# A change to a kernel

A Trainium2 kernel in Tile for eight cores. Each change is traced through the code before it is run; then its result is given, and at the end why.

## The inputs

From the reference program:

~~~python
kernel_name = 'mk_decoder_postln_d1_seqx_r4_506d6e'
~~~

The reference program's inputs, by name, type and shape, before any split over the cores:

~~~text
x: bfloat16 [32, 128, 256]
ctx_1024: bfloat16 [32, 128, 256]
L0_attn_W_xproj: bfloat16 [96, 256]
L0_attn_W_dt: bfloat16 [256, 64]
L0_attn_b_dt: bfloat16 [256]
L0_attn_A_log: bfloat16 [256, 16]
L0_xattn_Wq: bfloat16 [256, 256]
L0_xattn_Wk: bfloat16 [256, 256]
L0_xattn_Wv: bfloat16 [256, 256]
L0_xattn_Wo: bfloat16 [256, 256]
L0_xattn_ln_gamma: bfloat16 [256]
L0_xattn_ln_beta: bfloat16 [256]
L0_ffn_Wg: bfloat16 [256, 8]
L0_ffn_W1: bfloat16 [8, 256, 1024]
L0_ffn_b1: bfloat16 [8, 1024]
L0_ffn_W2: bfloat16 [8, 1024, 256]
L0_ffn_b2: bfloat16 [8, 256]
~~~

## The kernel

This version passes the check below.

~~~python
import contextlib
import itertools
import concourse.bass as bass
import concourse.tile as tile
from concourse import mybir
BF = mybir.dt.bfloat16
F32 = mybir.dt.float32
ALU = mybir.AluOpType
ACT = mybir.ActivationFunctionType
AX = mybir.AxisListType
ALL = ("core_a", "core_b", "hbm")
GROUPS = [list(range(8))]
P = 128
NB = 4
D = 256
NS = 16
NH = 16
NE = 8
FF = 1024
KTOP = 1024
EPS = 1e-5
def input_shard_spec():
    return {
        "x": (ALL, None, None),
        "ctx_1024": (ALL, None, None),
    }
def kernel(tc: tile.TileContext, ins: dict, outs: list) -> None:
    nc = tc.nc
    with contextlib.ExitStack() as st:
        build(tc, nc, ins, outs[0], st)
def build(tc, nc, ins, out, st):
    ET = mybir.EngineType
    pid = nc.sync.partition_id()
    pid_v = nc.vector.partition_id()
    pid_g = nc.gpsimd.partition_id()
    cp = st.enter_context(tc.sbuf_pool(name="const", bufs=1))
    wp = st.enter_context(tc.sbuf_pool(name="work", bufs=2))
    sp = st.enter_context(tc.sbuf_pool(name="small", bufs=4))
    dp = st.enter_context(tc.tile_pool(name="dram", bufs=1, space=bass.MemoryType.DRAM))
    ps = st.enter_context(tc.psum_pool(name="ps", bufs=2))
    man = contextlib.ExitStack()
    man.enter_context(tc.manual_schedule(engines={ET.PE, ET.Activation, ET.DVE, ET.Pool, ET.SP}))
    def psum_dbx():
        return ps.tile([P, 512], F32, name="dbx", tag="big", bufs=6)
    def psum_y():
        return ps.tile([P, 256], F32, name="yacc", tag="yacc", bufs=1)
    def psum_big():
        return ps.tile([P, 512], F32, name="big", tag="big", bufs=6)
    def psum_sm(shape, dt=F32):
        return ps.tile(shape, dt, name="sm", tag="sm", bufs=1)
    ones = cp.tile([P, P], BF, name="ones")
    nc.vector.memset(ones[:], 1.0)
    ident = cp.tile([P, P], BF, name="ident")
    nc.gpsimd.affine_select(
        out=ident[:], in_=ones[:], compare_op=ALU.is_equal, fill=0.0, base=0, pattern=[[-1, P]], channel_multiplier=1
    )
    def transpose(dst, src, n):
        nc.tensor.transpose(dst, src, ident[0:n, 0:n])
    warm = ps.tile([P, P], F32, name="warm", tag="yacc", bufs=1)
    for _ in range(28):
        nc.tensor.matmul(warm[:], ones[:], ones[:], start=True, stop=True)
    x_g = [cp.tile([P, 2, D], BF, name=f"x_sb{g}") for g in range(2)]
    x_sb = [x_g[b // 2][:, b % 2] for b in range(NB)]
    xr = ins["x"][:].rearrange("b t d -> t b d")
    wx_n = cp.tile([96, D], BF, name="wx_n")
    nc.scalar.dma_start(out=wx_n[:], in_=ins["L0_attn_W_xproj"][:])
    nc.sync.dma_start(out=x_g[0][:], in_=xr[:, 0:2])
    wdt_n = cp.tile([P, 2, 64], BF, name="wdt_n")
    nc.scalar.dma_start(out=wdt_n[:], in_=ins["L0_attn_W_dt"][:].rearrange("(k p) r -> p k r", p=P))
    alog = cp.tile([P, 2, NS], BF, name="alog")
    nc.sync.dma_start(out=alog[:], in_=ins["L0_attn_A_log"][:].rearrange("(k p) n -> p k n", p=P))
    vec_n = cp.tile([6, P], BF, name="vec_n")
    nc.scalar.dma_start(out=vec_n[0:2, :], in_=ins["L0_attn_b_dt"][:].rearrange("(k p) -> k p", p=P))
    nc.scalar.dma_start(out=vec_n[2:4, :], in_=ins["L0_xattn_ln_gamma"][:].rearrange("(k p) -> k p", p=P))
    nc.scalar.dma_start(out=vec_n[4:6, :], in_=ins["L0_xattn_ln_beta"][:].rearrange("(k p) -> k p", p=P))
    nc.sync.dma_start(out=x_g[1][:], in_=xr[:, 2:4])
    c_sb = cp.tile([P, NB, D], BF, name="c_sb")
    nc.sync.dma_start(out=c_sb[:], in_=ins["ctx_1024"][:].rearrange("b t d -> t b d"))
    w_n = {}
    for nm in ("Wk", "Wv", "Wq", "Wo"):
        w_n[nm] = cp.tile([P, 2, D], BF, name="n_" + nm)
    def load_w(nm):
        nc.sync.dma_start(out=w_n[nm][:], in_=ins["L0_xattn_" + nm][:].rearrange("(k p) d -> p k d", p=P))
    negA = cp.tile([P, 2, NS], F32, name="negA")
    nc.scalar.activation(negA[:], alog[:], ACT.Exp)
    wxT = cp.tile([P, 2, 96], BF, name="wxT")
    t = psum_sm([P, 2, 96], BF)
    for k in range(2):
        transpose(t[:, k], wx_n[:, k * P : (k + 1) * P], 96)
    nc.vector.tensor_copy(wxT[:], t[:])
    xT = cp.tile([P, 2, NB, P], BF, name="xT")
    for g in range(2):
        t = psum_big()[:].bitcast(BF).rearrange("p (k b l) -> p k b l", k=4, b=2)[:, 0:2]
        for bb in range(2):
            for k in range(2):
                transpose(t[:, k, bb], x_sb[2 * g + bb][:, k * P : (k + 1) * P], P)
        nc.vector.tensor_copy(xT[:, :, 2 * g : 2 * g + 2], t)
    wdtT = cp.tile([64, 2, P], BF, name="wdtT")
    t = psum_sm([64, 2, P], BF)
    for k in range(2):
        transpose(t[:, k], wdt_n[:, k, :], P)
    nc.vector.tensor_copy(wdtT[:], t[:])
    vT_ps = psum_sm([P, 6], BF)
    transpose(vT_ps[:], vec_n[:], 6)
    vT = cp.tile([P, 6], F32, name="vT")
    nc.vector.tensor_copy(vT[:], vT_ps[:])
    xTf = xT[:].rearrange("p k b l -> p k (b l)")
    dtl = cp.tile([64, NB * P], BF, name="dtl")
    pl = psum_big()
    for k in range(2):
        nc.tensor.matmul(pl[0:64, :], wxT[:, k, 0:64], xTf[:, k, :], start=(k == 0), stop=(k == 1))
    nc.vector.tensor_copy(dtl[:], pl[0:64, :])
    pz = [psum_dbx(), psum_dbx()]
    delta_t = [cp.tile([P, NB, P], BF, name=f"delta{dt}") for dt in range(2)]
    delta = [[delta_t[dt][:, 2 * g : 2 * g + 2] for dt in range(2)] for g in range(2)]
    for dt in range(2):
        nc.tensor.matmul(pz[dt][:], wdtT[:, dt, :], dtl[:], start=True, stop=True)
        nc.scalar.activation(
            delta_t[dt][:].rearrange("p b l -> p (b l)"), pz[dt][:], ACT.Softplus, bias=vT[:, dt : dt + 1]
        )
    nc.scalar.preload_act_table_set("natural_log_exp_and_others")
    def act_e(*args, **kw):
        return nc.scalar.activation(*args, **kw).ins
    pb = psum_sm([P, NB, NS])
    for b in range(NB):
        for k in range(2):
            nc.tensor.matmul(pb[:, b, :], xT[:, k, b], wxT[:, k, 64:80], start=(k == 0), stop=(k == 1))
    b_tok = cp.tile([P, NB, NS], BF, name="b_tok")
    nc.vector.tensor_copy(b_tok[:], pb[:])
    pc = psum_big()
    for k in range(2):
        nc.tensor.matmul(pc[0:16, :], wxT[:, k, 80:96], xTf[:, k, :], start=(k == 0), stop=(k == 1))
    cT = cp.tile([16, NB, P], BF, name="cT")
    nc.vector.tensor_copy(cT[:].rearrange("n b l -> n (b l)"), pc[0:16, :])
    u = [cp.tile([P, D], BF, name=f"u{b}") for b in range(NB)]
    c_dram = dp.tile([NB, NS, P], BF, name="c_dram")
    bdiag = [[None] * 4 for _ in range(NB)]
    def make_u(b):
        t = psum_sm([P, D], BF)
        for dt in range(2):
            transpose(t[:, dt * P : (dt + 1) * P], delta[b // 2][dt][:, b % 2, :], P)
        nc.vector.tensor_tensor(u[b][:], t[:], x_sb[b], ALU.mult)
    def make_bdiag(b, c, eng):
        bd = wp.tile([P, 4, P], BF, name="bdiag", tag="bdiag", bufs=8)
        bsrc = b_tok[:, b, c * 4 : c * 4 + 4].unsqueeze(2).to_broadcast([P, 4, P])
        if eng is nc.gpsimd:
            nc.gpsimd.affine_select(
                out=bd[:], in_=bsrc, compare_op=ALU.is_equal, fill=0.0, base=0, pattern=[[0, 4], [-1, P]], channel_multiplier=1
            )
        else:
            eng.tensor_tensor(bd[:], ident[:].unsqueeze(1).to_broadcast([P, 4, P]), bsrc, ALU.mult)
        bdiag[b][c] = bd
    a_t = {}
    def make_a_tile(g, dt, c):
        a = cp.tile([P, 2, 4, P], BF, name="a", tag=f"a{dt}{c}")
        nc.gpsimd.memset(a[:, :, :, 0:1], 0.0)
        a_t[g, dt, c] = a
    def exp_a(g, dt, n):
        act_e(
            a_t[g, dt, n // 4][:, :, n % 4, 1:P],
            delta[g][dt][:, :, 1:P],
            ACT.Exp,
            scale=negA[:, dt, n : n + 1],
        )
    for dt in range(2):
        for c in range(4):
            make_a_tile(0, dt, c)
    nc.vector.tensor_scalar(negA[:], negA[:], -1.0, None, ALU.mult)
    make_u(0)
    make_bdiag(0, 0, nc.vector)
    for c in range(1, 4):
        make_bdiag(0, c, nc.gpsimd)
    for n in range(4):
        exp_a(0, 0, n)
    for b in range(1, NB):
        make_u(b)
    c_bc = []
    def load_cbc(b):
        cb = cp.tile([P, NS * P], BF, name="c_bc", tag="cbc", bufs=2)
        nc.sync.dma_start(
            out=cb[:], in_=c_dram[b].rearrange("n l -> (n l)").unsqueeze(0).to_broadcast([P, NS * P])
        )
        c_bc.append(cb)
    nc.sync.dma_start(out=c_dram[:].rearrange("b n l -> n b l"), in_=cT[:])
    load_w("Wk")
    load_cbc(0)
    load_w("Wv")
    load_w("Wq")
    load_cbc(1)
    load_w("Wo")
    wg = cp.tile([P, 2, NE], BF, name="wg")
    nc.sync.dma_start(out=wg[:], in_=ins["L0_ffn_Wg"][:].rearrange("(k p) e -> p k e", p=P))
    wgc = cp.tile([P, 2, 1], BF, name="wgc")
    nc.sync.dma_start(
        out=wgc[:], in_=ins["L0_ffn_Wg"][:].rearrange("(k p) e -> p k e", p=P)[:, :, bass.ds(pid, 1)]
    )
    b1_n = cp.tile([64, P], BF, name="b1_n")
    nc.sync.dma_start(out=b1_n[:], in_=ins["L0_ffn_b1"][:].rearrange("e (f p) -> (e f) p", p=P))
    b2_sb = cp.tile([NE, D], BF, name="b2_sb")
    nc.sync.dma_start(out=b2_sb[:], in_=ins["L0_ffn_b2"][:])
    w1a = cp.tile([P, NE, 2, FF], BF, name="w1a")
    w2a = cp.tile([P, NE, 8, D], BF, name="w2a")
    w1 = [w1a[:, e] for e in range(NE)]
    w2 = [w2a[:, e] for e in range(NE)]
    for e in range(NE):
        nc.sync.dma_start(out=w1[e], in_=ins["L0_ffn_W1"][e].rearrange("(k p) f -> p k f", p=P))
        nc.sync.dma_start(out=w2[e], in_=ins["L0_ffn_W2"][e].rearrange("(k p) d -> p k d", p=P))
        if e == 3:
            load_cbc(2)
    load_cbc(3)
    hm = cp.tile([P, 8], BF, name="hm")
    nc.gpsimd.affine_select(
        out=hm[:], in_=ones[:, 0:8], compare_op=ALU.is_ge, fill=0.0, base=0, pattern=[[-16, 8]], channel_multiplier=1
    )
    nc.gpsimd.affine_select(
        out=hm[:], in_=hm[:], compare_op=ALU.is_ge, fill=0.0, base=15, pattern=[[16, 8]], channel_multiplier=-1
    )
    qsc = cp.tile([P, 4], F32, name="qsc")
    nc.gpsimd.tensor_scalar(qsc[:], vT[:, 2:6], 0.25, None, ALU.mult)
    iota_p = cp.tile([P, 1], F32, name="iota_p")
    nc.gpsimd.iota(iota_p[:], pattern=[[0, 1]], base=0, channel_multiplier=1, allow_small_or_imprecise_dtypes=True)
    nhalf = cp.tile([P, 1], F32, name="nhalf")
    nc.gpsimd.memset(nhalf[:], -0.5)
    eps_t = cp.tile([P, 1], F32, name="eps_t")
    nc.gpsimd.memset(eps_t[:], EPS)
    last_exp = [None]
    def ln_stats(src, late=False):
        stt = sp.tile([P, 6], F32, name="bnst")
        nc.vector.bn_stats(stt[:], src)
        mv = sp.tile([P, 2], F32, name="bnmv")
        nc.vector.bn_aggr(mv[:], stt[:])
        rs = sp.tile([P, 2], F32, name="rstd")
        if late:
            nc.gpsimd.tensor_scalar(rs[:, 1:2], mv[:, 1:2], EPS, None, ALU.add)
            nc.gpsimd.tensor_tensor(rs[:, 0:1], rs[:, 1:2], nhalf[:], ALU.pow)
        else:
            act_e(rs[:, 1:2], mv[:, 1:2], ACT.Ln, bias=eps_t[:])
            last_exp[0] = act_e(rs[:, 0:1], rs[:, 1:2], ACT.Exp, scale=-0.5)
        return mv, rs
    def ln_nmr(mr):
        mv, rs = mr
        nm = sp.tile([P, 2], F32, name="nm")
        nc.scalar.activation(nm[:, 1:2], mv[:, 0:1], ACT.Copy, scale=-1.0)
        nc.scalar.activation(nm[:, 0:1], nm[:, 1:2], ACT.Copy, scale=rs[:, 0:1])
        return nm
    def ln_apply_act(dst, src, mr, nm):
        nc.scalar.activation(dst, src, ACT.Identity, scale=mr[1][:, 0:1], bias=nm[:, 0:1])
    def ln_apply(dst, src, mr):
        mv, rs = mr
        nc.vector.tensor_scalar(dst, src, mv[:, 0:1], rs[:, 0:1], ALU.subtract, ALU.mult)
    wT = {}
    def make_wT(nm):
        wT[nm] = cp.tile([P, 2, D], BF, name="T_" + nm)
        t = psum_big()[:].bitcast(BF).rearrange("p (k d) -> p k d", k=4)[:, 0:2]
        for ki in range(2):
            for ko in range(2):
                transpose(t[:, ki, ko * P : (ko + 1) * P], w_n[nm][:, ko, ki * P : (ki + 1) * P], P)
        nc.vector.tensor_copy(wT[nm][:], t)
    kmask = {}
    v_aug = {}
    def kv(b):
        t = psum_sm([P, 2, P], BF)
        for k in range(2):
            transpose(t[:, k], c_sb[:, b, k * P : (k + 1) * P], P)
        cTb = wp.tile([P, 2, P], BF, name="cTb")
        nc.scalar.copy(cTb[:], t[:])
        yield
        pk = psum_big()
        for k in range(2):
            nc.tensor.matmul(pk[:, 0:D], cTb[:, k], wT["Wk"][:, k], start=(k == 0), stop=(k == 1))
        for k in range(2):
            nc.tensor.matmul(pk[:, D : 2 * D], cTb[:, k], wT["Wv"][:, k], start=(k == 0), stop=(k == 1))
        yield
        mr = ln_stats(pk[:, 0:D], late=(b == 3))
        nm = ln_nmr(mr) if b == 2 else None
        va = cp.tile([P, NH, 17], BF, name=f"vaug{b}")
        nc.gpsimd.memset(va[:, :, 16:17], 1.0)
        vcopy = nc.vector.tensor_copy if b < 2 else nc.scalar.copy
        vcopy(va[:, :, 0:16], pk[:, D : 2 * D].rearrange("p (h d) -> p h d", h=NH))
        v_aug[b] = va
        yield
        kn = wp.tile([P, D], BF, name="kn")
        if b == 2:
            ln_apply_act(kn[:], pk[:, 0:D], mr, nm)
        else:
            ln_apply(kn[:], pk[:, 0:D], mr)
        t = psum_sm([P, 2, P], BF)
        for k in range(2):
            transpose(t[:, k], kn[:, k * P : (k + 1) * P], P)
        kT = wp.tile([P, 2, P], BF, name="kT", bufs=2)
        if b < 2:
            yield
        for k in range(2):
            if b < 2:
                nc.vector.tensor_scalar(
                    kT[:, k], t[:, k], vT[:, 2 + k : 3 + k], vT[:, 4 + k : 5 + k], ALU.mult, ALU.add
                )
            else:
                nc.scalar.activation(
                    kT[:, k], t[:, k], ACT.Identity, scale=vT[:, 2 + k : 3 + k], bias=vT[:, 4 + k : 5 + k]
                )
        if b >= 2:
            yield
        km = cp.tile([P, 2, 8, P], BF, name="kmask", bufs=2)
        kmask[b] = km
        def mask_part(k, q):
            nc.gpsimd.tensor_tensor(
                km[:, k, q * 4 : q * 4 + 4],
                kT[:, k].unsqueeze(1).to_broadcast([P, 4, P]),
                hm[:, q * 4 : q * 4 + 4].unsqueeze(2).to_broadcast([P, 4, P]),
                ALU.mult,
            )
        mask_part(0, 0)
        mask_part(0, 1)
        yield
        mask_part(1, 0)
        mask_part(1, 1)
        yield
    negm = []
    for i in range(2):
        nm_t = cp.tile([P, P], BF, name=f"negm{i}")
        nc.gpsimd.memset(nm_t[:], 0.0)
        negm.append(nm_t)
    x2m12 = cp.tile([P, 2, D], BF, name="x2m12")
    x2m0 = cp.tile([P, D], BF, name="x2m0")
    x2m3 = cp.tile([P, D], BF, name="x2m3")
    x2m = [x2m0[:], x2m12[:, 0], x2m12[:, 1], x2m3[:]]
    xm = [cp.tile([P, 2, P], BF, name=f"xm{b}") for b in range(NB)]
    x2T = [cp.tile([P, 2, P], BF, name=f"x2T{b}") for b in range(NB)]
    pys = {}
    pd = {}
    def dbx(j):
        b, dt, ng = j // 8, (j % 8) // 4, j % 4
        pd[j] = psum_dbx()
        nc.tensor.matmul(
            pd[j][:],
            u[b][:, dt * P : (dt + 1) * P],
            bdiag[b][ng][:].rearrange("p n l -> p (n l)"),
            start=True,
            stop=True,
        )
    hcs = {}
    def ymm(b, q):
        dt, g2 = q // 2, q % 2
        if q == 0:
            pys[b] = psum_y()
            nc.tensor.matmul(pys[b][:], ident[:], x_sb[b], start=True, stop=True)
        for n in range(8):
            nc.tensor.matmul(
                pys[b][:, dt * P : (dt + 1) * P],
                hcs[b, q][:, n * P : (n + 1) * P],
                ident[:],
                start=False,
                stop=(g2 == 1 and n == 7),
                skip_group_check=True,
            )
    POOL_HC = {(b, q) for b in range(3) for q in (0, 1, 2)} | {(3, 0)}
    def stage1(b):
        for q in range(4):
            dt, g2 = q // 2, q % 2
            h = wp.tile([P, 8 * P], BF, name="h", bufs=2)
            for g in range(2):
                j = b * 8 + q * 2 + g
                nc.vector.tensor_tensor_scan(
                    h[:, g * 512 : (g + 1) * 512],
                    a_t[b // 2, dt, g2 * 2 + g][:, b % 2].rearrange("p n l -> p (n l)"),
                    pd[j][:],
                    0.0,
                    ALU.mult,
                    ALU.add,
                )
                if 0 < j < 30:
                    dbx(j + 2)
                if g == 0:
                    hc = wp.tile([P, 8 * P], BF, name="hc", bufs=3)
                    hcs[b, q] = hc
                    if q >= 2:
                        ymm(b, q - 2)
                sl = slice(g * 512, (g + 1) * 512)
                if (b, q) in POOL_HC:
                    nc.gpsimd.tensor_tensor(
                        hc[:, sl], h[:, sl], c_bc[b][:, g2 * 1024 + g * 512 : g2 * 1024 + (g + 1) * 512], ALU.mult
                    )
                elif g == 1:
                    nc.vector.tensor_tensor(hc[:], h[:], c_bc[b][:, g2 * 1024 : (g2 + 1) * 1024], ALU.mult)
                yield
        ymm(b, 2)
        ymm(b, 3)
        yield
    def attention(b):
        cpy = nc.vector.tensor_copy if b == 3 else nc.scalar.copy
        x1 = wp.tile([P, D], BF, name="x1")
        mr = ln_stats(pys[b][:], late=(b == 2))
        nm = ln_nmr(mr) if b == 1 else None
        yield
        if b == 1:
            ln_apply_act(x1[:], pys[b][:], mr, nm)
        else:
            ln_apply(x1[:], pys[b][:], mr)
        t = psum_sm([P, 2, P], BF)
        for k in range(2):
            transpose(t[:, k], x1[:, k * P : (k + 1) * P], P)
        x1T = wp.tile([P, 2, P], BF, name="x1T")
        cpy(x1T[:], t[:])
        pq = psum_big()[:, 0:D]
        for k in range(2):
            nc.tensor.matmul(pq, x1T[:, k], wT["Wq"][:, k], start=(k == 0), stop=(k == 1))
        yield
        mr = ln_stats(pq, late=(b >= 2))
        nm = ln_nmr(mr) if b == 1 else None
        yield
        qn = wp.tile([P, D], BF, name="qn")
        if b == 1:
            ln_apply_act(qn[:], pq, mr, nm)
        else:
            ln_apply(qn[:], pq, mr)
        t = psum_sm([P, 2, P], BF)
        for k in range(2):
            transpose(t[:, k], qn[:, k * P : (k + 1) * P], P)
        qT = wp.tile([P, 2, P], BF, name="qT")
        for k in range(2):
            if b == 3:
                nc.vector.tensor_scalar(
                    qT[:, k], t[:, k], qsc[:, k : k + 1], qsc[:, 2 + k : 3 + k], ALU.mult, ALU.add
                )
            else:
                nc.scalar.activation(
                    qT[:, k], t[:, k], ACT.Identity, scale=qsc[:, k : k + 1], bias=qsc[:, 2 + k : 3 + k]
                )
        mx = sp.tile([P, NH], F32, name="mx")
        def smax(c):
            s_ps = psum_big()
            nc.tensor.matmul(
                s_ps[:],
                qT[:, c // 2],
                kmask[b][:, c // 2, (c % 2) * 4 : (c % 2) * 4 + 4, :].rearrange("p h k -> p (h k)"),
                start=True,
                stop=True,
            )
            return s_ps
        def smax2(c, s_ps):
            nc.vector.tensor_reduce(
                mx[:, c * 4 : (c + 1) * 4], s_ps[:].rearrange("p (h k) -> p h k", h=4), AX.X, ALU.max
            )
        if b < 3:
            yield
        s0 = smax(0)
        s1 = smax(1)
        yield
        smax2(0, s0)
        s2 = smax(2)
        smax2(1, s1)
        s3 = smax(3)
        yield
        smax2(2, s2)
        smax2(3, s3)
        ngm = negm[b % 2]
        nc.vector.tensor_scalar(ngm[:, 0:NH], mx[:], -1.0, None, ALU.mult)
        t = psum_sm([P, P], BF)
        transpose(t[:], ngm[:], P)
        mT = wp.tile([P, P], BF, name="mT")
        cpy(mT[:], t[:])
        ats_ = {}
        def st_exp(c):
            st_ps = psum_big()
            for hh in range(4):
                h = c * 4 + hh
                o = st_ps[:, hh * P : (hh + 1) * P]
                nc.tensor.matmul(o, kmask[b][:, c // 2, h % 8, :], qT[:, c // 2], start=True, stop=False)
                nc.tensor.matmul(o, ident[:, h : h + 1].to_broadcast([P, P]), mT[:], start=False, stop=True)
            at = wp.tile([P, 512], BF, name="at", bufs=2)
            act_e(at[:], st_ps[:], ACT.Exp)
            ats_[c] = at
        yield
        st_exp(0)
        st_exp(1)
        yield
        pctx = psum_big()[:, 0 : NH * 17].rearrange("p (h d) -> p h d", h=NH)
        def ctx(c):
            for hh in range(4):
                h = c * 4 + hh
                nc.tensor.matmul(
                    pctx[:, h, :], ats_[c][:, hh * P : (hh + 1) * P], v_aug[b][:, h, :], start=True, stop=True
                )
        if b == 3:
            st_exp(2)
            st_exp(3)
            ctx(0)
            ctx(1)
        else:
            ctx(0)
            st_exp(2)
            ctx(1)
            st_exp(3)
        yield
        ctx(2)
        ctx(3)
        yield
        rc = sp.tile([P, NH, 1], F32, name="rc")
        nc.vector.reciprocal(rc[:], pctx[:, :, 16:17])
        cn = wp.tile([P, NH, 16], BF, name="cn")
        nc.vector.tensor_tensor(cn[:], pctx[:, :, 0:16], rc[:].to_broadcast([P, NH, 16]), ALU.mult)
        t = psum_sm([P, 2, P], BF)
        cnf = cn[:].rearrange("p h d -> p (h d)")
        for k in range(2):
            transpose(t[:, k], cnf[:, k * P : (k + 1) * P], P)
        cnT = wp.tile([P, 2, P], BF, name="cnT")
        cpy(cnT[:], t[:])
        po = psum_big()[:, 0:D]
        nc.tensor.matmul(po, ident[:], x1[:], start=True, stop=False)
        for k in range(2):
            nc.tensor.matmul(po, cnT[:, k], wT["Wo"][:, k], start=False, stop=(k == 1))
        yield
        mr = ln_stats(po, late=(b >= 1))
        nm = ln_nmr(mr) if b == 1 else None
        yield
        x2 = wp.tile([P, D], BF, name="x2")
        if b == 1:
            ln_apply_act(x2[:], po, mr, nm)
        else:
            ln_apply(x2[:], po, mr)
        t = psum_sm([P, 2, P], BF)
        for k in range(2):
            transpose(t[:, k], x2[:, k * P : (k + 1) * P], P)
        cpy(x2T[b][:], t[:])
        gather_x2(b)
        yield
    wgr = cp.tile([P, 2, P], BF, name="wgr")
    rng = cp.tile([P, 1], F32, name="rng")
    b1T = cp.tile([P, 64], F32, name="b1T")
    phalf = cp.tile([P, 1], F32, name="phalf")
    nc.gpsimd.memset(phalf[:], 0.5)
    NR = 3
    steps = [cp.tile([P, 1], F32, name=f"step{r}") for r in range(NR)]
    lom = [cp.tile([P, 1], F32, name=f"lom{r}") for r in range(NR)]
    tpre = [cp.tile([P, 1], F32, name=f"tpre{r}") for r in range(NR)]
    tp = [cp.tile([P, 1], F32, name=f"tp{r}") for r in range(NR)]
    lo = [cp.tile([P, 1], F32, name=f"lo{r}") for r in range(NR + 1)]
    def setup():
        nc.gpsimd.tensor_copy(wgr[:], wgc[:].to_broadcast([P, 2, P]))
        yield
        pn = psum_sm([P, 65])
        for k in range(2):
            nc.tensor.matmul(pn[:, 0:1], wgr[:, k], wgc[:, k], start=(k == 0), stop=(k == 1))
        nc.scalar.activation(rng[:], pn[:, 0:1], ACT.Copy, bias=1e-20)
        nc.gpsimd.tensor_tensor(rng[:], rng[:], phalf[:], ALU.pow)
        for r in range(NR):
            nc.gpsimd.tensor_scalar(steps[r][:], rng[:], R2 / (128.0 ** (r + 1)), None, ALU.mult)
        nc.gpsimd.tensor_scalar(lo[0][:], rng[:], -R2 / 2, None, ALU.mult)
        nc.gpsimd.tensor_tensor(tp[0][:], iota_p[:], steps[0][:], ALU.mult)
        nc.gpsimd.tensor_tensor(tp[0][:], tp[0][:], lo[0][:], ALU.add)
        yield
        t = psum_sm([P, 64], BF)
        transpose(t[:], b1_n[:], 64)
        nc.scalar.copy(b1T[:], t[:])
        yield
    R2 = 32.0 * 1.02
    s01 = cp.tile([P, 2, 2, 512], F32, name="s01", tag="s01")
    s_all = [s01[:, 0], s01[:, 1]] + [cp.tile([P, 2, 512], F32, name=f"s_all{b}")[:] for b in (2, 3)]
    s_loc = [cp.tile([P, NE], F32, name=f"s_loc{b}") for b in range(NB)]
    ev = {}
    junk = cp.tile([P, 1024], mybir.dt.uint8, name="junk")
    junk2 = cp.tile([P, 1024], BF, name="junk2", tag="junk2")
    cnt0 = cp.tile([P, 5], F32, name="cnt0")
    def gather_x2(b):
        ev[b] = wp.tile([P, 8, 2 * P], BF, name="ev", tag="ev", bufs=2)
        with tc.collective(replica_groups=GROUPS, shared_outs=[ev[b][:]], sems=1) as cc:
            inc = cc.remote_dma_broadcast_einops(
                ev[b][:],
                x2T[b][:].rearrange("p k t -> p (k t)"),
                remote_sem=cc.sems[0],
                repeat="R p f -> S p R f",
            )
            cc.wait_inc(cc.sems[0], inc, acquire=[ev[b][:]], expected_ns=3500)
    def logits(b, count=False):
        for half in range(2):
            pr = psum_big()
            for k in range(2):
                nc.tensor.matmul(
                    pr[:].rearrange("p (r t) -> p r t", r=4),
                    wgr[:, k],
                    ev[b][:, half * 4 : (half + 1) * 4, k * P : (k + 1) * P],
                    start=(k == 0),
                    stop=(k == 1),
                )
            nc.scalar.copy(s_all[b][:, half], pr[:])
            if count:
                nc.vector.tensor_scalar(
                    junk[:, 0:512], pr[:], tp[0][:, 0:1], 0.0, ALU.is_ge, ALU.add, accum_out=cnt0[:, 3 + half : 4 + half]
                )
    def mix(b):
        for k in range(2):
            eng, pd_ = (nc.gpsimd, pid_g) if b == 0 else (nc.vector, pid_v)
            eng.tensor_copy(
                xm[b][:, k].rearrange("p (r t) -> p r t", r=8), ev[b][:, :, bass.ds(pd_ * 16 + k * P, 16)]
            )
        yield
        if b == 3:
            t = psum_big()[:].bitcast(BF).rearrange("p (k t) -> p k t", k=8)[:, 0:2]
        else:
            t = psum_sm([P, 2, P], BF)[:]
        for k in range(2):
            transpose(t[:, k], xm[b][:, k], P)
        nc.scalar.copy(x2m[b], t.rearrange("p k t -> p (k t)"))
        pl = psum_big()[:, 0:NE] if b == 3 else psum_sm([P, NE])[:]
        for k in range(2):
            nc.tensor.matmul(pl, xm[b][:, k], wg[:, k], start=(k == 0), stop=(k == 1))
        nc.scalar.copy(s_loc[b][:], pl)
        yield
    o_sb = {}
    def make_o(b):
        o = cp.tile([P, NE, D], BF, name=f"o{b}")
        o_sb[b] = [o[:, e] for e in range(NE)]
    def ffn_single(b):
        make_o(b)
        prev = None
        pend = []
        def flush():
            while pend:
                dst, po = pend.pop()
                nc.scalar.copy(dst, po[:, 0:D])
        def l1(e, hf, hid):
            ph = psum_dbx()
            for f4 in range(4):
                f = hf * 4 + f4
                for k in range(2):
                    nc.tensor.matmul(
                        ph[:, f4 * P : (f4 + 1) * P],
                        w1[e][:, k, f * P : (f + 1) * P],
                        xm[b][:, k],
                        start=(k == 0),
                        stop=(k == 1),
                    )
            for f4 in range(4):
                f = hf * 4 + f4
                nc.scalar.activation(
                    hid[:, f], ph[:, f4 * P : (f4 + 1) * P], ACT.Gelu, bias=b1T[:, e * 8 + f : e * 8 + f + 1]
                )
        def l2(e, hid, po, hf):
            for f in range(hf * 4, hf * 4 + 4):
                nc.tensor.matmul(po[:, 0:D], hid[:, f], w2[e][:, f], start=(f == 0), stop=(f == 7))
            if hf == 1:
                pend.append((o_sb[b][e], po))
        for e in range(NE + 1):
            if e < NE:
                hid = wp.tile([P, 8, P], BF, name="hid", bufs=2)
                l1(e, 0, hid)
                flush()
                yield
            if prev is not None:
                po = psum_dbx()
                l2(*prev, po, 0)
                yield
            if e < NE:
                l1(e, 1, hid)
                yield
            if prev is not None:
                l2(*prev, po, 1)
                yield
            prev = (e, hid)
        flush()
        yield
    thr = cp.tile([P, NE, 1], F32, name="thr")
    def count(dst, b, r):
        nc.vector.tensor_scalar(
            junk[:],
            s_all[b].rearrange("p h t -> p (h t)"),
            tp[r][:, 0:1],
            0.0,
            ALU.is_ge,
            ALU.add,
            accum_out=dst,
        )
    def thr_pre(r):
        nc.vector.tensor_tensor(lom[r][:], lo[r][:], steps[r][:], ALU.subtract)
        if r + 1 < NR:
            nc.vector.scalar_tensor_tensor(tpre[r][:], iota_p[:], steps[r + 1][:, 0:1], lom[r][:], ALU.mult, ALU.add)
    def thr_counts(r):
        cd = cp.tile([P, 2], F32, name=f"cd{r}")
        sg = cp.tile([P, 2], F32, name=f"sg{r}")
        for i, b in enumerate((2, 3)):
            nc.scalar.activation(
                junk2[:],
                s_all[b].rearrange("p h t -> p (h t)"),
                ACT.Sign,
                scale=-1.0,
                bias=tp[r][:],
                accum_out=sg[:, i : i + 1],
            )
        for i in range(2):
            count(cd[:, i : i + 1], i, r)
        thr_pre(r)
        return cd, sg
    def thr_end(r, cnts):
        cs = cp.tile([P, 1], F32, name=f"cs{r}")
        ind = cp.tile([P, 1], BF, name=f"ind{r}")
        if r == 0:
            nc.vector.tensor_reduce(cs[:], cnt0[:], AX.X, ALU.add)
            nc.vector.tensor_scalar(ind[:], cs[:], float(KTOP) - 0.5, None, ALU.is_ge)
        else:
            cd, sg = cnts
            c2 = cp.tile([P, 2], F32, name=f"cc{r}")
            nc.vector.scalar_tensor_tensor(c2[:], sg[:], -0.5, cd[:], ALU.mult, ALU.add, accum_out=cs[:])
            nc.vector.tensor_scalar(ind[:], cs[:], float(KTOP) - 0.5 - 1024.0, None, ALU.is_ge)
        pj = psum_sm([P, 1])
        nc.tensor.matmul(pj[:], ones[:], ind[:], start=True, stop=True)
        if r + 1 < NR:
            nc.vector.scalar_tensor_tensor(
                tp[r + 1][:], pj[:], steps[r][:, 0:1], tpre[r][:], ALU.mult, ALU.add
            )
        nc.vector.scalar_tensor_tensor(lo[r + 1][:], pj[:], steps[r][:, 0:1], lom[r][:], ALU.mult, ALU.add)
    gm = cp.tile([P, NB, NE], F32, name="gm")
    gmb = cp.tile([P, NB, NE], BF, name="gmb")
    gt = cp.tile([P, NB, NE], F32, name="gt")
    msk = cp.tile([P, NB, NE], F32, name="msk")
    def thresholds():
        with tc.collective(replica_groups=GROUPS, shared_outs=[thr[:]], sems=1) as cc:
            inc = cc.remote_dma_broadcast_einops(
                thr[:], lo[NR][:], remote_sem=cc.sems[0], repeat="R p f -> S p R f"
            )
            cc.wait_inc(cc.sems[0], inc, acquire=[thr[:]], expected_ns=600)
    def gate_vals(b):
        nc.scalar.activation(gt[:, b], s_loc[b][:], ACT.Tanh, scale=0.5)
        nc.vector.tensor_scalar(gt[:, b], gt[:, b], 0.5, 0.5, ALU.mult, ALU.add)
    def gates():
        for b in (1, 2, 3, 0):
            nc.vector.tensor_tensor(msk[:, b], s_loc[b][:], thr[:].rearrange("p e o -> p (e o)"), ALU.is_ge)
        nc.vector.tensor_tensor(gm[:], gt[:], msk[:], ALU.mult)
        nc.vector.tensor_copy(gmb[:], gm[:])
    NSP = 3
    upper = cp.tile([P, P], BF, name="upper")
    nc.gpsimd.affine_select(
        out=upper[:], in_=ones[:], compare_op=ALU.is_ge, fill=0.0, base=0, pattern=[[1, P]], channel_multiplier=-1
    )
    iota_s = cp.tile([P, P], BF, name="iota_s")
    nc.gpsimd.iota(
        iota_s[:], pattern=[[1, P]], base=1, channel_multiplier=0, allow_small_or_imprecise_dtypes=True
    )
    posm = cp.tile([P, NSP, NE], F32, name="posm")
    cnt_i = cp.tile([1, 1], mybir.dt.int32, name="cnt_i")
    def ranks():
        mskb = cp.tile([P, NB, NE], BF, name="mskb")
        nc.vector.tensor_copy(mskb[:], msk[:])
        pr = psum_sm([P, 4, NE])
        nc.tensor.matmul(pr[:, 0:3], upper[:], mskb[:, 1:4], start=True, stop=True)
        nc.tensor.matmul(
            pr[:, 1:3], ones[:], mskb[:, 1:2].to_broadcast([P, 2, NE]), start=False, stop=True, skip_group_check=True
        )
        nc.tensor.matmul(pr[:, 2:3], ones[:], mskb[:, 2:3], start=False, stop=True, skip_group_check=True)
        nc.vector.tensor_tensor(posm[:], pr[:, 0:3], msk[:, 1:4], ALU.mult)
        pc = psum_sm([P, NE])
        for b in range(1, 4):
            nc.tensor.matmul(pc[:], ones[:], mskb[:, b], start=(b == 1), stop=(b == 3))
        cm = cp.tile([P, 1], F32, name="cm")
        nc.vector.tensor_reduce(cm[:], pc[:], AX.X, ALU.max)
        nc.vector.tensor_copy(cnt_i[:], cm[0:1, :])
    accs = []
    gmT = cp.tile([NE, NB, P], BF, name="gmT")
    def acc_start():
        a12 = psum_dbx()
        a3 = psum_y()
        accs.extend([a12[:, 0:D], a12[:, D : 2 * D], a3[:]])
        nc.tensor.matmul(a12[:], ident[:], x2m12[:].rearrange("p b d -> p (b d)"), start=True, stop=True)
        nc.tensor.matmul(a3[:], ident[:], x2m3[:], start=True, stop=True)
        t = psum_sm([NE, NB, P], BF)
        for b in range(NB):
            transpose(t[:, b], gmb[:, b], P)
        nc.vector.tensor_copy(gmT[:], t[:])
        yield
        for i in range(NSP):
            nc.tensor.matmul(accs[i], gmT[:, i + 1], b2_sb[:], start=False, stop=True, skip_group_check=True)
        yield
    def cut(ap, e):
        return ap[:, e : e + 1] if isinstance(e, int) else ap[:, bass.ds(e, 1)]
    def sp_gather(e, shift=0):
        pt = wp.tile([P, NSP, P], BF, name="pt", bufs=2)
        for i in range(NSP):
            pos = cut(posm[:, i], e)
            if shift:
                pos_s = sp.tile([P, 1], F32, name="pos_s")
                nc.vector.tensor_scalar(pos_s[:], pos, -float(shift), None, ALU.add)
                pos = pos_s[:]
            nc.vector.tensor_scalar(pt[:, i], iota_s[:], pos, None, ALU.is_equal)
        pg = psum_big()
        for k in range(2):
            for i in range(NSP):
                nc.tensor.matmul(
                    pg[:, k * P : (k + 1) * P],
                    x2m[i + 1][:, k * P : (k + 1) * P],
                    pt[:, i],
                    start=(i == 0),
                    stop=(i == NSP - 1),
                )
        for i in range(NSP):
            nc.tensor.matmul(pg[:, 256:257], pt[:, i], cut(gmb[:, i + 1], e), start=(i == 0), stop=(i == NSP - 1))
        xe = wp.tile([P, 2, P], BF, name="xe")
        nc.vector.tensor_copy(xe[:].rearrange("p k t -> p (k t)"), pg[:, 0:256])
        gs = sp.tile([P, 1], F32, name="gs")
        nc.vector.tensor_copy(gs[:], pg[:, 256:257])
        tp_ = psum_sm([P, NSP, P], BF)
        for i in range(NSP):
            transpose(tp_[:, i], pt[:, i], P)
        ptT = wp.tile([P, NSP, P], BF, name="ptT")
        nc.vector.tensor_copy(ptT[:], tp_[:])
        return xe, gs, ptT
    def sp_l1(e, xe):
        hid = wp.tile([P, 8, P], BF, name="hid", bufs=2)
        for hf in range(2):
            ph = psum_big()
            for f4 in range(4):
                f = hf * 4 + f4
                for k in range(2):
                    if isinstance(e, int):
                        w = w1[e][:, k, f * P : (f + 1) * P]
                    else:
                        w = w1a[:].rearrange("p e k f -> p (e k f)")[
                            :, bass.ds(e * (2 * FF) + (k * FF + f * P), P)
                        ]
                    nc.tensor.matmul(ph[:, f4 * P : (f4 + 1) * P], w, xe[:, k], start=(k == 0), stop=(k == 1))
            for f4 in range(4):
                f = hf * 4 + f4
                if isinstance(e, int):
                    bias = b1T[:, e * 8 + f : e * 8 + f + 1]
                else:
                    bias = b1T[:, bass.ds(e * 8 + f, 1)]
                nc.scalar.activation(hid[:, f], ph[:, f4 * P : (f4 + 1) * P], ACT.Gelu, bias=bias)
        return hid
    def sp_l2(e, hid, gs):
        po = psum_big()
        for f in range(8):
            if isinstance(e, int):
                w = w2[e][:, f]
            else:
                w = w2a[:].rearrange("p e f d -> p (e f d)")[:, bass.ds(e * (8 * D) + f * D, D)]
            nc.tensor.matmul(po[:, 0:D], hid[:, f], w, start=(f == 0), stop=(f == 7))
        oe = wp.tile([P, D], BF, name="oe")
        nc.vector.tensor_scalar(oe[:], po[:, 0:D], gs[:], None, ALU.mult)
        return oe
    def sp_scatter(ptT, oe):
        for i in range(NSP):
            nc.tensor.matmul(accs[i], ptT[:, i], oe[:], start=False, stop=True, skip_group_check=True)
    def combine(b):
        pr = psum_big()[:, 0:D]
        nc.tensor.matmul(pr, ident[:], x2m[b], start=True, stop=False)
        nc.tensor.matmul(pr, gmT[:, b], b2_sb[:], start=False, stop=False)
        dga = cp.tile([P, 8, P], BF, name="dg", tag="junk2")
        for h in range(2):
            dg = dga[:, h * 4 : h * 4 + 4]
            for e4 in range(4):
                e = h * 4 + e4
                nc.vector.tensor_scalar(dg[:, e4], ident[:], gm[:, b, e : e + 1], None, ALU.mult)
            yield
            for e4 in range(4):
                e = h * 4 + e4
                nc.tensor.matmul(pr, dg[:, e4], o_sb[b][e], start=False, stop=(e == NE - 1))
        yield
        mr = ln_stats(pr, late=True)
        yield
        x3 = wp.tile([P, D], BF, name="x3")
        ln_apply(x3[:], pr, mr)
        send([(b, x3)])
        store(b, nc.sync)
        yield
    out1 = out[:].rearrange("(R b) (r t) d -> b R t r d", b=NB, t=16)
    out2 = out[:].rearrange("(R b) (r t) d -> R t b r d", b=NB, t=16)
    fin = {}
    def make_fin(b):
        if b < 2:
            fin[b] = wp.tile([P, 8, D], BF, name=f"fin{b}", tag="ev", bufs=2)[:]
        else:
            f23 = cp.tile([P, 2, 8, D], BF, name="fin23", tag="s01")
            fin[2], fin[3], fin["23"] = f23[:, 0], f23[:, 1], f23
    def send(groups):
        for b, _ in groups:
            if b < 3:
                make_fin(b)
        with tc.collective(replica_groups=GROUPS, shared_outs=[fin[b] for b, _ in groups], sems=len(groups)) as cc:
            incs = []
            for i, (b, x3) in enumerate(groups):
                incs.append(
                    cc.remote_dma_broadcast_einops(fin[b], x3[:], remote_sem=cc.sems[i], repeat="R p f -> S p R f")
                )
            for i, (b, x3) in enumerate(groups):
                cc.wait_inc(cc.sems[i], incs[i], acquire=[fin[b]], expected_ns=3500)
    def store(b, eng2=nc.scalar):
        for R in range(8):
            eng = nc.sync if R % 2 == 0 else eng2
            if b < 2:
                eng.dma_start(out=out1[b, R], in_=fin[b][R * 16 : (R + 1) * 16])
            else:
                eng.dma_start(
                    out=out2[R, :, 2:4].rearrange("t b r d -> t (b r) d"),
                    in_=fin["23"][R * 16 : (R + 1) * 16].rearrange("p b r d -> p (b r) d"),
                )
    def finish_sparse():
        mv = cp.tile([P, NSP, 2], F32, name="mv3")
        stt = cp.tile([P, NSP, 6], F32, name="bnst3")
        for i in range(NSP):
            nc.vector.bn_stats(stt[:, i], accs[i])
        for i in range(NSP):
            nc.vector.bn_aggr(mv[:, i], stt[:, i])
        rs = cp.tile([P, NSP, 1], F32, name="rs3")
        nc.gpsimd.tensor_scalar(rs[:], mv[:, :, 1:2], EPS, None, ALU.add)
        nc.gpsimd.tensor_tensor(rs[:], rs[:], nhalf[:].unsqueeze(1).to_broadcast([P, NSP, 1]), ALU.pow)
        groups = []
        for i in range(NSP):
            x3 = wp.tile([P, D], BF, name="x3s", bufs=3)
            nc.vector.tensor_scalar(x3[:], accs[i], mv[:, i, 0:1], rs[:, i], ALU.subtract, ALU.mult)
            groups.append((i + 1, x3))
        send(groups)
        store(1)
        store(2)
    def adv(g, n=1):
        for _ in range(n):
            if next(g, "end") == "end":
                return False
        return True
    def acts(lst):
        for f in lst:
            f()
            yield
    def exp_iter(g):
        for dt in range(2):
            for n in range(NS):
                if g == 0 and dt == 0 and n < 4:
                    continue
                if g == 1 and n % 4 == 0:
                    make_a_tile(1, dt, n // 4)
                exp_a(g, dt, n)
                yield
    ex0 = exp_iter(0)
    ex1 = exp_iter(1)
    kvg = [kv(b) for b in range(NB)]
    mx = [mix(b) for b in range(NB)]
    atg = [attention(b) for b in range(NB)]
    def bd(b, c):
        return lambda: make_bdiag(b, c, nc.gpsimd)
    def kvs(b):
        return lambda: adv(kvg[b])
    def wt(nm):
        return lambda: make_wT(nm)
    def mk_u(b):
        return lambda: make_u(b)
    side = {
        0: {
            0: [wt("Wk"), kvs(0), bd(1, 0)],
            1: [wt("Wv"), kvs(0)],
            2: [kvs(0), kvs(1)],
            3: [kvs(0), kvs(1), bd(1, 1)],
            4: [kvs(0), kvs(1)],
            5: [kvs(0), kvs(1), bd(1, 2)],
            6: [kvs(1), wt("Wq")],
            7: [kvs(1), bd(1, 3), wt("Wo")],
        },
        1: {
            0: [],
            1: [bd(2, 0)],
            2: [bd(2, 1)],
            4: [bd(2, 2)],
            6: [bd(2, 3)],
        },
        2: {
            0: [bd(3, 0)],
            1: [bd(3, 1)],
            3: [kvs(2), bd(3, 2)],
            4: [kvs(2), bd(3, 3)],
            5: [kvs(2)],
            6: [kvs(2)],
            7: [kvs(2)],
        },
        3: {
            0: [kvs(2)],
            1: [kvs(3)],
            2: [kvs(3)],
            3: [kvs(3)],
            4: [kvs(3)],
            5: [kvs(3)],
            6: [kvs(3)],
        },
    }
    stp = setup()
    ffn0 = ffn_single(0)
    ex1_n = {1: [0, 4, 4, 4, 4, 4, 2, 2], 2: [0, 2, 2, 2, 2, 0, 0, 0]}
    adv(ex0, 4)
    for j in range(3):
        dbx(j)
    for b in range(NB):
        s = stage1(b)
        for i in range(8):
            adv(s)
            if b == 3 and i == 7:
                adv(s)
            if b >= 2 and i < 5:
                adv(atg[b - 2])
            for f in side[b].get(i, ()):
                f()
            if b >= 1:
                adv(atg[b - 1])
            if b == 3 and i == 7:
                adv(atg[2])
            if b == 2 and i in (1, 3, 5):
                adv(stp)
            if b == 2 and i >= 6:
                adv(mx[0])
            if b == 3 and 1 <= i <= 6:
                adv(ffn0)
            if b == 3 and i == 6:
                nc.scalar.preload_act_table_set("natural_log_exp_and_others")
            if b == 3 and i == 5:
                logits(0)
            if b == 0:
                adv(ex0, 4)
            elif b in (1, 2):
                adv(ex1, ex1_n[b][i])
        if b < 3:
            adv(s)
    units = {0: 2, 2: 1, 3: 1, 4: 1, 9: 1, 10: 1}
    for i in range(12):
        adv(atg[3])
        if i in (0, 1, 2, 4):
            adv(atg[2])
        if i == 2:
            count(cnt0[:, 0:1], 0, 0)
        adv(ffn0, units.get(i, 0))
        if i == 1:
            logits(1)
        if i == 4:
            nc.scalar.preload_act_table_set("natural_log_exp_and_others")
            adv(mx[1])
        if i == 6:
            count(cnt0[:, 1:2], 1, 0)
        if i == 8:
            adv(mx[1])
        if i == 7:
            nc.scalar.preload_act_table_set("gelu_and_others")
            logits(2)
        if i in (9, 10):
            adv(mx[2])
    adv(mx[1])
    adv(mx[2])
    count(cnt0[:, 2:3], 2, 0)
    thr_pre(0)
    adv(ffn0, 2)
    for b in range(3):
        gate_vals(b)
    logits(3, count=True)
    adv(mx[3])
    thr_end(0, None)
    for r in (1, 2):
        c = thr_counts(r)
        if r == 1:
            adv(mx[3])
        adv(ffn0)
        thr_end(r, c)
        if r == 1:
            gate_vals(3)
        adv(ffn0)
    thresholds()
    adv(ffn0, 2)
    gates()
    ranks()
    ast = acc_start()
    adv(ast)
    g = sp_gather(0)
    adv(ffn0)
    adv(ast)
    prev = None
    cmb = combine(0)
    for e in range(NE):
        xe, gs, ptT = g
        hid = sp_l1(e, xe)
        if prev is not None:
            sp_scatter(*prev)
        adv(ffn0)
        if e + 1 < NE:
            g = sp_gather(e + 1)
        if not adv(ffn0):
            adv(cmb)
        oe = sp_l2(e, hid, gs)
        if not adv(ffn0):
            adv(cmb)
        prev = (ptT, oe)
    cnt_v = nc.values_load(cnt_i[:], min_val=0, max_val=NSP * P)
    sp_scatter(*prev)
    man.close()
    st.enter_context(tc.manual_schedule(engines={ET.SP}))
    with tc.If(cnt_v > P):
        with tc.For_i(0, NE, 1) as ei:
            for r in (1, 2):
                xe, gs, ptT = sp_gather(ei, r * P)
                hid = sp_l1(ei, xe)
                sp_scatter(ptT, sp_l2(ei, hid, gs))
    finish_sparse()
~~~

## The check

Each version is built for the chip and then run in the instruction-level simulator with its race detector on. The run must end, and the outputs must be finite and agree with the reference within bounds. A version can fail by a data race, a semaphore race, a deadlock, NaN or inf, wrong values, a read of memory that it has not written, or a refusal by the build. The simulator fills memory that was never written with NaN and refuses most reads of bytes that still belong to an earlier tile. Tile gives a tile its slot at its first write; tiles of one tag take their slots in the order in which the code first writes them, while other ready work may be reordered; a deadlock over slots is found when the kernel is built.

## Change 1, to the kernel above

~~~diff
--- before.py
+++ after.py
@@ -390,7 +390,7 @@
     def attention(b):
         cpy = nc.vector.tensor_copy if b == 3 else nc.scalar.copy
         x1 = wp.tile([P, D], BF, name="x1")
-        mr = ln_stats(pys[b][:], late=(b == 2))
+        mr = ln_stats(pys[b][:], late=(b >= 2))
         nm = ln_nmr(mr) if b == 1 else None
         yield
         if b == 1:
@@ -583,11 +583,11 @@
                     start=(k == 0),
                     stop=(k == 1),
                 )
-            nc.scalar.copy(s_all[b][:, half], pr[:])
             if count:
                 nc.vector.tensor_scalar(
                     junk[:, 0:512], pr[:], tp[0][:, 0:1], 0.0, ALU.is_ge, ALU.add, accum_out=cnt0[:, 3 + half : 4 + half]
                 )
+            nc.scalar.copy(s_all[b][:, half], pr[:])
     def mix(b):
         for k in range(2):
             eng, pd_ = (nc.gpsimd, pid_g) if b == 0 else (nc.vector, pid_v)
@@ -803,8 +803,11 @@
         ptT = wp.tile([P, NSP, P], BF, name="ptT")
         nc.vector.tensor_copy(ptT[:], tp_[:])
         return xe, gs, ptT
-    def sp_l1(e, xe):
-        hid = wp.tile([P, 8, P], BF, name="hid", bufs=2)
+    hid_s = []
+    def sp_l1(e, xe, slot):
+        if not hid_s:
+            hid_s.append(cp.tile([P, 2, 8, P], BF, name="hid_s", tag="s_all2"))
+        hid = hid_s[0][:, slot]
         for hf in range(2):
             ph = psum_big()
             for f4 in range(4):
@@ -1014,7 +1017,7 @@
                 adv(ex1, ex1_n[b][i])
         if b < 3:
             adv(s)
-    units = {0: 2, 2: 1, 3: 1, 4: 1, 9: 1, 10: 1}
+    units = {0: 2, 2: 1, 4: 1, 10: 1}
     for i in range(12):
         adv(atg[3])
         if i in (0, 1, 2, 4):
@@ -1024,7 +1027,7 @@
         adv(ffn0, units.get(i, 0))
         if i == 1:
             logits(1)
-        if i == 4:
+        if i == 2:
             nc.scalar.preload_act_table_set("natural_log_exp_and_others")
             adv(mx[1])
         if i == 6:
@@ -1040,7 +1043,7 @@
     adv(mx[2])
     count(cnt0[:, 2:3], 2, 0)
     thr_pre(0)
-    adv(ffn0, 2)
+    adv(ffn0, 3)
     for b in range(3):
         gate_vals(b)
     logits(3, count=True)
@@ -1068,7 +1071,7 @@
     cmb = combine(0)
     for e in range(NE):
         xe, gs, ptT = g
-        hid = sp_l1(e, xe)
+        hid = sp_l1(e, xe, e % 2)
         if prev is not None:
             sp_scatter(*prev)
         adv(ffn0)
@@ -1088,6 +1091,6 @@
         with tc.For_i(0, NE, 1) as ei:
             for r in (1, 2):
                 xe, gs, ptT = sp_gather(ei, r * P)
-                hid = sp_l1(ei, xe)
+                hid = sp_l1(ei, xe, r - 1)
                 sp_scatter(ptT, sp_l2(ei, hid, gs))
     finish_sparse()
~~~

### Trace

1. The hunks in order.
 - `attention`: the first `ln_stats` takes `late` for b=3 too, so `rstd` comes from Pool instead of ACT.
 - `logits`: the ACT copy of `pr` into `s_all` moves after the DVE count; touches a "big" bank, `junk`, `cnt0`.
 - `sp_l1`: `hid` becomes a half of one `hid_s` tile, pool `const`, tag `s_all2`, chosen by `slot`.
 - `units`: entries 3 and 9 removed.
 - The table preload and first `adv(mx[1])` move from i=4 to i=2.
 - `adv(ffn0, 2)` becomes 3 after the loop.
 - Two calls pass `e % 2` and `r - 1`.

2. Late path for b=3. The lines are `nc.gpsimd.tensor_scalar(rs[:, 1:2], mv[:, 1:2], EPS, None, ALU.add)` and the `ALU.pow` with `nhalf`. `mv` and `rs` are `small` tiles in SBUF. The Trainium skill's PSUM page bars GpSimd from PSUM, and `bn_stats`, which reads `pys[3]`, stays on DVE. `nhalf` is memset to -0.5 near the start. The result is (var+eps)^-0.5, the same quantity as exp(-0.5·ln(var+eps)). For b=3 `ln_apply` reads `rs[:, 0:1]`, which the pow writes. The add and pow write columns 1 and 0 of one tile, and Tile's waits cover that read after write. Closed.

3. Is the `logits` reorder safe on the bank? DVE reads `pr`, then ACT reads `pr`. The skill's PSUM page counts read against read on one bank as a collision, but Tile serializes two engines on one bank of a tensor, in either order. The DVE instruction needs only `pr`, `tp[0]`, `junk` and `cnt0`; `tp[0]` is written in `setup` during b=2. It waits for nothing from the later ACT copy, so no cycle arises. With count=False the text is equivalent. Closed.

4. Does `hid_s` fit the slot? `s_all2` is [P,2,512] F32: 2·512·4 = 4096 bytes per partition. `hid_s` is [P,2,8,128] BF: 2·8·128·2 = 4096 bytes. The tag of `s_all[2]` must be its name: `s_all2` and `s_all3` live together in a bufs=1 pool, so they cannot share one tag. No growth.

5. Is anything of `s_all[2]` still wanted when `hid_s` is first written? Its writer is `logits(2)` at i=7. Its readers are `count(cnt0[:, 2:3], 2, 0)` and the Sign activations of `thr_counts(1)` and `thr_counts(2)`. All stand before `thresholds()`, and `sp_l1(0, xe, 0)` stands after `ranks()` and `acc_start`. So the release depends only on earlier instructions: no cycle over the slot, and no stale read.

6. Slot trips. e=0 writes half 0, and `sp_l2(0)` reads it in the same trip. e=1 uses half 1; e=2 rewrites half 0 after PE reads ordered by dependency; e=7 uses half 1. All eight f columns are written (hf 0 and 1, f4 0..3) before `sp_l2` reads `hid[:, f]`. In `For_i`, r=1 and r=2 give halves 0 and 1. The tile is created outside the loop, and the back edge is an all-engine barrier, so the next trip cannot overwrite early. `hid_s[0][:, slot]` is [P,8,P], the shape formerly used. The dense `hid` tag now serves only `ffn_single`, where at most e and e-1 are live: two buffers suffice.

7. Does `ffn0` still finish before `combine`? Yields: 2 for e=0, 4 each for e=1..7 (28), 2 for e=8, 1 at the end: 33. Calls: 6 in b=3; 5 by `units`; 3; 4 in the two threshold rounds; 2; 1: total 21. The sparse loop then makes 3 per trip: e=3 ends at 33, which is the final `flush`. At e=4 the first call ends the generator and the later two advance `cmb`. From e=4 to 7 that is 8 advances; `combine` has 5 yields, with `send` and `store` before the fifth. Every `o_sb[0][e]` is written before it is read.

8. The moved mix. `mix(1)` reads `ev[1]`. `attention(1)` gets 8 advances in b=2 and 5 in b=3; its thirteenth step runs `gather_x2(1)`, at b=3, i=4. So i=2 of the later loop is after it, and `logits(1)` at i=1 already reads it. The second `mx[1]` step stays at i=8. `ev[3]` takes that slot at i=11, after both readers.

9. Are Gelu and the preload in conflict? `ffn0` step 9 (i=2, before the preload) is `l1(2,1)` with Gelu. Step 10 at i=4 is `l2`, no Gelu. Step 11 at i=10 is `l1(3,0)`, after the Gelu preload at i=7. The skill's ScalarE page also says a load is normally placed before each activation that needs one.

10. Could the "big" tag, 6 slots, now lock? The dense `po` of step 8 (i=0) is flushed only by step 11 at i=10, longer than before. Others at i=3..4: the `po` of attention(2), one; `s0`, `s1`, with `s2` written after `smax2(0)` releases `s0`. That is 1+1+2 live, about 5 at a transition. At i=1: dense `po`, one of attention(2), `pq`, and the two `pr` of `logits(1)`: 5. At i=7: dense `po`, `pctx`, one `st_ps` at a time, then two of `logits(2)`: at most 4 or so. In the sparse loop at e=3: `a12`, two pending dense `po`, one `pg` or `ph`, at most one more: 5. Later `a12`, `pr` of `combine`, and working tiles. No new tile needs a seventh slot, so no cycle forms.

11. Weighing. The riskiest new access is the first Gelu write into the `s_all2` slot; the Sign reads that end that tile's life all precede it in the code, and Tile waits on their release. The space is equal, the generators run out in order, and the PSUM slots suffice. No fault was met, so the version is expected to pass.

Verdict before the run: it passes the check (chance of passing: 90 in 100).

### Result

The version passed the check.

## Why change 1 passed

A near version deadlocked:

~~~text
concourse.bass_interp.DeadlockException: Deadlock detected!
Tile hid_2114 (needed by I-2124, InstActivation from kernel.py::826) is waiting for a slot of tag 'hid' (without tag= or offset=, a tile's tag is its name) of pool 'work' (bufs=2); all of that tag's slots are held by hid_1986, hid_2099.
If the tiles on a line above must be live at the same time, raise bufs= for their tag or give some of them another tag.
Core 0, ins I-2125, InstActivation from kernel.py::826 deadlocked waiting for instruction I-2124, InstActivation from kernel.py::826 to start in instruction I-2125
[cut]
~~~

From that version to this one:

~~~diff
--- before.py
+++ after.py
@@ -804,6 +804,9 @@
         nc.vector.tensor_copy(ptT[:], tp_[:])
         return xe, gs, ptT
-    def sp_l1(e, xe):
-        hid = wp.tile([P, 8, P], BF, name="hid", bufs=2)
+    hid_s = []
+    def sp_l1(e, xe, slot):
+        if not hid_s:
+            hid_s.append(cp.tile([P, 2, 8, P], BF, name="hid_s", tag="s_all2"))
+        hid = hid_s[0][:, slot]
         for hf in range(2):
             ph = psum_big()
@@ -1069,5 +1072,5 @@
     for e in range(NE):
         xe, gs, ptT = g
-        hid = sp_l1(e, xe)
+        hid = sp_l1(e, xe, e % 2)
         if prev is not None:
             sp_scatter(*prev)
@@ -1089,5 +1092,5 @@
             for r in (1, 2):
                 xe, gs, ptT = sp_gather(ei, r * P)
-                hid = sp_l1(ei, xe)
+                hid = sp_l1(ei, xe, r - 1)
                 sp_scatter(ptT, sp_l2(ei, hid, gs))
     finish_sparse()
~~~

The easiest break was `hid`. `ffn_single` and the sparse loop interleave, and by the calls the dense generator has made 21 steps when the loop starts (22 in the kernel before the change). Each trip advances it three times, the third after `sp_l2`.

In the near version `sp_l1` also drew from `hid` with `bufs=2`. In trip e=2, dense tiles 6 and 7 hold both slots. Tile 6 is last read by `l2(6,1)`, step 30, which that trip issues only after `sp_l2`. `sp_l2` needs the sparse `hid`, whose Gelu waits for a slot. The kernel's `manual_schedule` lists PE, so PE issues its matmuls in the order written and `l2(6,1)` cannot pass `sp_l2`: a cycle. The message fits: `hid_2114` waits while `hid_1986` and `hid_2099` hold the tag. By the line numbers of the diff, line 826 is the Gelu of `sp_l1`, so the waiting tile is a sparse one; that the three are sparse tile 2 and dense tiles 6 and 7 follows from the count of steps, since the message does not number them so.

The kernel before the change shared the tag too, but one step ahead: step 30 fell before `sp_l2` of e=2.

Here `hid_s.append(cp.tile([P, 2, 8, P], BF, name="hid_s", tag="s_all2"))` takes the sparse tile out of the tag. Its 4096 bytes equal those of `s_all2`, whose last reads, the Sign passes of `thr_counts`, precede `sp_l1`. `e % 2` alternates halves.

On a chip. No chip run of this version is shown, and a pass in the simulator leaves that open.

The trace in hindsight. The forecast was right. Step 6 decided it with "The dense `hid` tag now serves only `ffn_single`", and step 5 cleared the `s_all2` slot. The trace did not show that sharing the tag at 21 steps would lock. Step 4 inferred the default tag; the message states that a tile's tag is its name.

Step 10 is false three times. "`s2` written after `smax2(0)` releases `s0`": the matmul of `s2` needs any free slot, not that of `s0`, so `s0` to `s3` can be live with the dense `po` and that of `attention(2)`, 6 and not "about 5". "one `st_ps` at a time": for b=3 `st_exp(2)` and `st_exp(3)` are both issued before `ctx(0)`, and `at` has two buffers, so two are live; with the dense `po`, `pctx` and the two `pr` of `logits(2)` that is up to 6, not "at most 4 or so". "at most one more: 5": in trip e=3 `a12`, two dense `po`, two `ph` and `pg` can be live, 6, still within `bufs=6`. The pass settles that no slot cycle was built.

To carry over. When two interleaved generators share a tag and a change shifts one of them by a step, check trip by trip that the instruction releasing the older slot is issued before the first in-order instruction that needs the newly written tile.
